# A change to a kernel

A Trainium2 kernel in raw Bass. Each change is traced through the code before it is run; then its result is given, and at the end why.

## The inputs

The reference program's inputs, by name, type and shape:

~~~text
x: float32 [1, 512, 512]
ctx_1024: float32 [1, 8192, 512]
L0_xattn_Wq: float32 [512, 512]
L0_xattn_bq: float32 [512]
L0_xattn_Wk: float32 [512, 512]
L0_xattn_bk: float32 [512]
L0_xattn_Wv: float32 [512, 512]
L0_xattn_bv: float32 [512]
L0_xattn_Wo: float32 [512, 512]
L0_xattn_bo: float32 [512]
L0_attn_W_qkv: float32 [512, 1536]
L0_attn_qn_w: float32 [512]
L0_attn_kn_w: float32 [512]
L0_attn_W_out: float32 [512, 512]
L0_attn_b_out: float32 [512]
L0_ffn_Wr: float32 [512, 8]
L0_ffn_router_bias: float32 [8]
L0_ffn_Wg: float32 [4, 512, 256]
L0_ffn_Wu: float32 [4, 512, 256]
L0_ffn_Wd: float32 [4, 256, 512]
L0_ffn_conv_w: float32 [4, 1, 512]
L0_ffn_conv_b: float32 [512]
~~~

## The kernel

This version passes the check below. Parts that the changes do not touch are left out, as marked.

~~~python
from contextlib import ExitStack
import concourse.bass as bass
from concourse import mybir
ALU = mybir.AluOpType
ACT = mybir.ActivationFunctionType
AX = mybir.AxisListType
F32 = mybir.dt.float32
F32R = mybir.dt.float32r
P = 128
D = 512
C = D // P
T = 512
TT = T // P
KEYS = 8192
KB = 512
NB = KEYS // KB
KC = KB // P
STEPS = NB * TT
GROUP = 2 * TT
GROUPS = STEPS // GROUP
HALF = T // 2
# ... lines 22 to 29 left out
E = 8
EM = 4
HID = 256
# ... lines 33 to 39 stand in the diff
PIECE = C * HID
PIECES = [("g", 0), ("u", 0), ("g", 1), ("u", 1), ("d", 0), ("g", 2), ("u", 2), ("d", 1), ("g", 3), ("u", 3),
          ("d", 2), ("d", 3)]
COLS = {}
NCOLS = 0
for _name, _n in (("bq", C), ("bk", C), ("bv", C), ("qn", C), ("conv_b", C), ("conv_w", C * TAPS), ("wr", C * E)):
    COLS[_name] = NCOLS
# ... lines 47 to 49 left out
def perceiver_block(nc, x, ctx_t, ctx_n, wq_t, wk_in, wv_t, wo_t, wqkv_in, wout_in, pieces, cols_in, rows_in, out):
    with ExitStack() as stack:
        def sb(name, shape, dt=F32, on=stack):
            return on.enter_context(nc.sbuf_tensor(name, shape, dt))
        def sem(name):
            return stack.enter_context(nc.semaphore(name))
        bank = stack.enter_context(nc.psum_tensor("bank", [P, 8, 512], F32))
        ident = sb("ident", [P, P])
        cols = sb("cols", [P, NCOLS])
        rows = sb("rows", [P, NROWS])
        xs = sb("xs", [P, TT, D])
        xn = sb("xn", [P, TT, D])
        stats = sb("stats", [P, TT, 6])
        mv = sb("mv", [P, TT, 2])
# ... lines 64 to 69 stand in the diff
        def col(name, i):
            a = COLS[name] + i
            return cols[:, a:a + 1]
# ... lines 73 to 75 left out
        def at(kib, name, shape, dt=F32):
            size = 4
            for n in shape[1:]:
                size *= n
            assert kib * 1024 + size <= ARENA * 1024
            return nc.alloc_sbuf_tensor_at(name, shape, dt, offset=base + int(kib * 1024))
        def parts(kib, name, shape):
            size = 4
            for n in shape[1:]:
                size *= n
            return at(kib, name + "_h", shape, F32R), at(kib + size / 1024, name + "_l", shape, F32R)
        xT = parts(0, "xT", [P, C, T])
        wq = parts(16, "wq", [P, C, D])
        wk = parts(32, "wk", [P, C, D])
# ... lines 90 to 97 stand in the diff
        wo = parts(32, "wo", [P, C, D])
        qk = parts(48, "qk", [P, C, T])
        raw_t = [at(64 + 8 * b, f"raw_t{b}", [P, C, KB]) for b in range(2)]
        raw_n = [at(80 + 8 * b, f"raw_n{b}", [P, KC, D]) for b in range(2)]
        ct = [parts(96 + 16 * b, f"ct{b}", [P, C, KB]) for b in range(2)]
        cn = [parts(128 + 16 * b, f"cn{b}", [P, KC, D]) for b in range(2)]
        probs = [at(160 + 2 * b, f"probs{b}", [P, KB]) for b in range(2)]
        pt = [parts(164 + 4 * b, f"pt{b}", [P, KC, P]) for b in range(2)]
        acc = xn
        small = at(175.5, "small", [P, 11 * TT])
# ... lines 108 to 110 left out
        block_max, neg_max, exp_bias, key_bias, alpha, row_sum, den, inv_den = (stat(n) for n in range(2, 10))
        kvmask = at(172.5, "kvmask", [P, VW])
        lower = at(173.25, "lower", [P, E, E])
        wr = parts(175.6875, "wr", [P, C, E])
        wqkv = [ct[0], cn[0], ct[1]]
        wout = cn[1]
        vT = parts(48, "vT", [P, C, T])
        square = at(48, "square", [P, D])
        qs = at(64, "qs", [P, TT, D])
        ks = at(72, "ks", [P, TT, D])
        vs = at(80, "vs", [P, TT, C, VW])
        qrT = at(160, "qrT", [P, C, T])
        kv = at(168.25, "kv", [P, C, VW])
        heads = qs
        late = at(62, "late", [P, 512])
# ... lines 126 to 138 left out
        sig = late_stat(160, TT, E)
# ... lines 140 to 146 left out
        piece_raw = [at(176 + 4 * b, f"piece_raw{b}", [P, PIECE]) for b in range(2)]
        piece = [parts(k, f"piece{n}", [P, PIECE]) for n, k in enumerate((16, 24, 32, 40, 96, 104, 112, 120, 128, 136, 144, 152))]
        order = {(kind, e): n for n, (kind, e) in enumerate(PIECES)}
        xf = at(160, "xf", [P, C, PAD + T])
        score_rows = at(168.25, "score_rows", [E, T])
        above = at(170.25, "above", [P, TT, E, E])
        tied = at(171.25, "tied", [P, TT, E, E])
        conv = at(48, "conv", [P, C, T])
        relu_x = at(56, "relu_x", [P, 2, D])
        hid = [parts(64 + 4 * b, f"hid{b}", [P, T]) for b in range(3)]
        hid_full = [at(76 + 2 * b, f"hid_full{b}", [P, T]) for b in range(2)]
        act_g = [at(80 + 2 * b, f"act_g{b}", [P, T]) for b in range(2)]
        x_loaded = [sem(f"x_loaded{t}") for t in range(TT)]
        cols_loaded = sem("cols_loaded")
# ... lines 161 to 169 left out
        wq_ready = sem("wq_ready")
        wk_high = sem("wk_high")
        wk_ready = sem("wk_ready")
        wvo_high = sem("wvo_high")
        wvo_ready = sem("wvo_ready")
# ... lines 175 to 180 stand in the diff
        ln_step = sem("ln_step")
        var_ready = sem("var_ready")
        std_ready = sem("std_ready")
# ... lines 184 to 186 left out
        xh_ready = sem("xh_ready")
        xl_ready = sem("xl_ready")
        xf_ready = sem("xf_ready")
# ... lines 190 to 197 stand in the diff
        qk_psum = sem("qk_psum")
        qkh_ready = sem("qkh_ready")
        qkl_ready = sem("qkl_ready")
        keyb_psum = sem("keyb_psum")
        init_done = sem("init_done")
# ... lines 203 to 235 left out
        qrT_ready = sem("qrT_ready")
        kv_psum = sem("kv_psum")
        kv_ready = sem("kv_ready")
# ... lines 239 to 246 left out
        route_step = sem("route_step")
        scoreT_psum = sem("scoreT_psum")
        cw_ready = sem("cw_ready")
# ... lines 250 to 262 left out
        def wait(eng, s, n):
            if isinstance(n, int) and n <= 0:
                return
            eng.wait_ge(s, n)
        def over_steps(eng, step):
# ... lines 268 to 272 left out
            for u in range(GROUP):
                step(STEPS - GROUP + u, u, last=True)
        block = stack.enter_context(nc.Block())
        @block.sync
        def _(sp):
# ... lines 278 to 282 left out
            sp.dma_start(cols[:], cols_in).then_inc(cols_loaded, 16)
            sp.dma_start(wk_raw[:], wk_in).then_inc(wk_loaded, 16)
            for b in range(2):
                sp.dma_start(raw_t[b][:], ctx_t[b]).then_inc(raw_loaded[b], 16)
                sp.dma_start(raw_n[b][:], ctx_n[b]).then_inc(raw_loaded[b], 16)
# ... lines 288 to 293 left out
            with sp.Fori(1, NB // 2) as g:
                for b in range(2):
                    sp.wait_ge(ctxl_ready, g * (2 * TT) + (b - 1) * TT)
                    sp.dma_start(raw_t[b][:], ctx_t[bass.ds(g * 2 + b, 1)].rearrange("a p c k -> (a p) c k")).then_inc(raw_loaded[b], 16)
                    sp.dma_start(raw_n[b][:], ctx_n[bass.ds(g * 2 + b, 1)].rearrange("a p c k -> (a p) c k")).then_inc(raw_loaded[b], 16)
            for b in range(2):
                sp.wait_ge(ctxl_ready, (NB - 1 + b) * TT)
                sp.dma_start(raw_t[b][:], wqkv_in[2 * b]).then_inc(raw_loaded[b], 16)
                sp.dma_start(raw_n[b][:], wqkv_in[1] if b == 0 else wout_in).then_inc(raw_loaded[b], 16)
# ... lines 303 to 310 left out
        def _(pool):
            pool.memset(ident[:], 0.0).then_inc(ident_ready, 1)
            pool.wait_ge(ident_ready, 1)
            pool.affine_select(out=ident[:], in_=ident[:], compare_op=ALU.not_equal, fill=1.0, base=0,
                               pattern=[[-1, P]], channel_multiplier=1).then_inc(ident_ready, 1)
            for e in range(C):
                pool.wait_ge(wq_high, e + 1)
# ... lines 318 to 327 stand in the diff
            pool.tensor_tensor(wr[1][:].rearrange("p c e -> p (c e)"), cols[:, a:a + C * E],
                               wr[0][:].rearrange("p c e -> p (c e)").bitcast(F32), ALU.subtract).then_inc(wr_ready, 1)
            pool.wait_ge(xnT_psum, TT)
# ... lines 331 to 333 left out
            for t in range(TT):
                pool.tensor_tensor(xs[:, t, :], xs[:, t, :], row("bo"), ALU.add).then_inc(bo_added, 1)
            pool.wait_ge(qk_psum, 2 * C)
            for n, (raw, w, loaded) in enumerate(((wv_raw, wv, wv_loaded), (wo_raw, wo, wo_loaded))):
# ... lines 338 to 340 left out
                pool.tensor_tensor(w[1][:], raw[:], w[0][:].bitcast(F32), ALU.subtract).then_inc(wvo_ready, 1)
# ... lines 342 to 358 left out
            def split_piece(n):
# ... lines 360 to 362 left out
                pool.tensor_tensor(piece[n][1][:], piece_raw[n % 2][:], piece[n][0][:].bitcast(F32),
                                   ALU.subtract).then_inc(piece_ready, 1)
# ... lines 365 to 368 left out
            for t in range(TT):
                pool.tensor_tensor(xs[:, t, :], xs[:, t, :], row("b_out"), ALU.add).then_inc(bout_added, 1)
# ... lines 371 to 382 left out
        XT_BANKS = (0, 1, 2, 3)
        Q_BANKS = ((4, 5, 6, 7), (0, 1, 2, 3))
# ... lines 385 to 387 left out
        X1_BANKS = (6, 7, 0, 1)
        KQV_BANKS = (2, 3, 4, 5, 6, 7)
        QT_BANKS = (0, 1)
        KV_BANKS = (2, 3, 4, 5)
        LA_BANKS = (6, 0, 2, 4)
        HEAD_BANKS = (6, 7, 0, 1)
        X2_BANKS = (4, 5, 6, 7)
        MASKS = 2 + 2 * HG + E - 1
        @block.scalar
        def _(act):
            def std_of(n):
                t = n % TT
                act.wait_ge(var_ready, n + 1)
                act.activation(std[:, t:t + 1], var[:, t:t + 1], ACT.Sqrt).then_inc(std_ready, 1)
            def high_xT(n, banks):
                t = n % TT
                act.wait_ge(xnT_psum, n + 1)
                act.copy(xT[0][:, :, t * P:(t + 1) * P],
                         bank[:, banks[t], :].rearrange("p (c t) -> p c t", c=C)).then_inc(xh_ready, 1)
            def apply_of(n):
                t = n % TT
                act.wait_ge(shift_ready, n + 1)
                act.activation(xn[:, t, :], xs[:, t, :], ACT.Identity, bias=shift[:, t:t + 1],
                               scale=rstd[:, t:t + 1]).then_inc(xn_ready, 1)
# ... lines 412 to 443 stand in the diff
                act.copy(qk[0][:, c, h:h + HALF], bank[:, Q_BANKS[n // C][c], h:h + HALF]).then_inc(qkh_ready, 1)
            def step(i, u, last=False):
                if not (isinstance(i, int) and i == 0):
# ... lines 447 to 449 left out
                    act.copy(pt[b][0][:], bank[:, 2 + b, :].rearrange("p (c k) -> p c k", c=KC)).then_inc(pth_ready, 1)
                if isinstance(i, int) and i >= STEPS:
# ... lines 452 to 458 left out
                next_high(i, t, 1 - m)
            def next_high(i, t, nb):
                if t == 0:
                    act.wait_ge(raw_loaded[nb], (i + TT - nb * TT) * 4 + 32)
                if t < 2:
                    wait(act, s_done, i - t)
                    act.copy(ct[nb][0][:, 2 * t:2 * t + 2, :], raw_t[nb][:, 2 * t:2 * t + 2, :]).then_inc(ctxh_ready, 1)
                else:
                    v = 2 * (t - 2)
                    wait(act, pv_done, i - t)
                    act.copy(cn[nb][0][:, v:v + 2, :], raw_n[nb][:, v:v + 2, :]).then_inc(ctxh_ready, 1)
            over_steps(act, step)
            step(STEPS, 0, last=True)
            act.wait_ge(wvo_ready, 2)
            high_xT(TT + 0, ON_BANKS)
            high_xT(TT + 1, ON_BANKS)
            next_high(STEPS, 0, 1)
            high_xT(TT + 2, ON_BANKS)
            high_xT(TT + 3, ON_BANKS)
            next_high(STEPS + 1, 1, 1)
            for n in range(2 * C):
                c, h = n % C, n // C * HALF
# ... lines 481 to 493 stand in the diff
                act.activation(rms[:, t, s:s + 1], rms[:, t, s:s + 1], ACT.Sqrt).then_inc(rms_ready, 1)
            def square_of(t, s, done):
                act.wait_ge(done, t + 1)
# ... lines 497 to 500 left out
            def queries(t):
                act.wait_ge(qsT_psum, t + 1)
                for c in range(C):
                    ins = act.activation(qrT[:, c, t * P:(t + 1) * P], bank[:, QT_BANKS[t % 2], c * P:(c + 1) * P],
                                         ACT.Relu, scale=col("qn", c))
                ins.then_inc(qrT_ready, 1)
            for t in range(TT):
# ... lines 508 to 513 left out
                act.copy(vs[:, t, :, 0:P],
                         bank[:, KQV_BANKS[(3 * t + 2) % 6], :].rearrange("p (c k) -> p c k", c=C)).then_inc(v_ready, 1)
                if t < 2:
                    high_xT(2 * TT + t + 2, X1_BANKS)
# ... lines 518 to 541 stand in the diff
                wait(act, down_psum, (m - 2) * TT)
                act.copy(hid[m % 3][0][:], hid_full[m % 2][:]).then_inc(hidh_ready, 1)
            act.wait_ge(route_psum, 2)
            act.activation(score_rows[:], bank[0:E, 4, :], ACT.Sigmoid).then_inc(sig_ready, 1)
            for m in range(M):
# ... lines 547 to 551 left out
                if 2 <= m < 2 + TT:
                    t = m - 2
                    act.wait_ge(cw_ready, 1)
# ... lines 555 to 558 left out
        def _(dve):
            lnc = [0]
            def ln_chain(ins):
                ins.then_inc(ln_step, 1)
                lnc[0] += 1
                dve.wait_ge(ln_step, lnc[0])
            def ln_stats(n):
# ... lines 566 to 568 left out
                dve.tensor_scalar(var[:, t:t + 1], mv[:, t, 1:2], LN_EPS, None, ALU.add).then_inc(var_ready, 1)
            def ln_scale(n):
# ... lines 571 to 573 left out
                dve.tensor_scalar(shift[:, t:t + 1], mv[:, t, 0:1], rstd[:, t:t + 1], -1.0, ALU.mult,
                                  ALU.mult).then_inc(shift_ready, 1)
            def low_xT(n, banks):
                t = n % TT
                dve.wait_ge(xh_ready, n + 1)
# ... lines 579 to 591 stand in the diff
                v = 2 * (t % 2)
# ... lines 593 to 621 stand in the diff
                    t, b = (u - 3) % TT, (u - 3) % 2
                    dve.wait_ge(pv_done, i - 2)
                    dve.wait_ge(alpha_ready, i - 2)
                    wait(dve, den_done, i - 3)
                    dve.scalar_tensor_tensor(out=acc[:, t, :], in0=acc[:, t, :], scalar=alpha[:, t:t + 1],
                                             in1=bank[:, 4 + b, :], op0=ALU.mult, op1=ALU.add).then_inc(acc_done, 1)
                    dve.scalar_tensor_tensor(out=den[:, t:t + 1], in0=den[:, t:t + 1], scalar=alpha[:, t:t + 1],
                                             in1=row_sum[:, t:t + 1], op0=ALU.mult, op1=ALU.add).then_inc(den_done, 1)
                    if last and i - 3 >= STEPS - TT:
                        dve.wait_ge(den_done, i - 2)
                        dve.reciprocal(inv_den[:, t:t + 1], den[:, t:t + 1]).then_inc(inv_ready, 1)
                        dve.wait_ge(inv_ready, t + 1)
# ... lines 634 to 640 stand in the diff
                    dve.reduce_max(block_max[:, t:t + 1], bank[:, b, :], AX.X).then_inc(max_step, 1)
                    dve.wait_ge(max_step, i * 2 + 1)
                    dve.tensor_scalar(run_max[:, 1 - m, t:t + 1], block_max[:, t:t + 1], key_bias[:, t:t + 1],
                                      run_max[:, m, t:t + 1], ALU.add, ALU.max).then_inc(max_step, 1)
                    dve.wait_ge(max_step, i * 2 + 2)
# ... lines 646 to 651 stand in the diff
                    dve.tensor_tensor(pt[b][1][:], bank[:, 2 + b, :].rearrange("p (c k) -> p c k", c=KC),
                                      pt[b][0][:].bitcast(F32), ALU.subtract).then_inc(ptl_ready, 1)
            over_steps(dve, step)
            step(STEPS, 0, last=True)
            low_xT(TT + 0, ON_BANKS)
            split_low(TT - 1, 0, STEPS + TT - 1)
            step(STEPS + 1, 1, last=True)
            low_xT(TT + 1, ON_BANKS)
            step(STEPS + 2, 2, last=True)
            low_xT(TT + 2, ON_BANKS)
            split_low(0, 1, STEPS + TT)
            low_xT(TT + 3, ON_BANKS)
            for n in range(2 * C):
                c, h = n % C, n // C * HALF
                dve.wait_ge(vTh_ready, n + 1)
# ... lines 667 to 676 stand in the diff
                dve.tensor_tensor(xs[:, t, :], xs[:, t, :], bank[:, Y_BANKS[t], :], ALU.add).then_inc(x1_ready, 1)
                dve.wait_ge(x1_ready, t + 1)
                ln_stats(TT + t)
                ln_scale(TT + t)
                if t >= 2:
                    low_xT(2 * TT + t - 2, X1_BANKS)
            def over_rms(t, s):
                n = 2 * t + s
                dve.wait_ge(q_ssq, n + 1)
                dve.tensor_scalar(rms[:, t, s:s + 1], ssq[:, t, s:s + 1], 1.0 / D, RMS_EPS, ALU.mult,
                                  ALU.add).then_inc(ms_ready, 1)
                dve.wait_ge(rms_ready, n + 1)
                dve.reciprocal(rrms[:, t, s:s + 1], rms[:, t, s:s + 1]).then_inc(rrms_ready, 1)
            for t in range(TT):
                over_rms(t, 0)
                dve.wait_ge(rrms_ready, 2 * t + 1)
                dve.scalar_tensor_tensor(out=ks[:, t, :], in0=bank[:, KQV_BANKS[3 * t % 6], :], scalar=rrms[:, t, 0:1],
                                         in1=row("kn"), op0=ALU.mult, op1=ALU.mult).then_inc(kw_ready, 1)
# ... lines 695 to 697 left out
                if t < 2:
                    low_xT(2 * TT + t + 2, X1_BANKS)
            dve.wait_ge(masks_ready, MASKS)
            for c in range(C):
                dve.wait_ge(kv_psum, c + 1)
                dve.tensor_tensor(kv[:, c, :], bank[:, KV_BANKS[c], 0:VW], kvmask[:], ALU.mult).then_inc(kv_ready, 1)
            for t in range(TT):
                dve.wait_ge(la_psum, t + 1)
                la = bank[:, LA_BANKS[t]:LA_BANKS[t] + 2, 0:2 * VW].rearrange("p b (g w) -> p b g w", g=2)
                dve.tensor_scalar(norm[:, t].rearrange("p (b g) h -> p b g h", b=2), la[:, :, :, P:VW], DEN_EPS, None,
                                  ALU.add).then_inc(norm_ready, 1)
# ... lines 709 to 711 left out
                for b in range(2):
                    ins = dve.tensor_tensor(
                        heads[:, t, b * 2 * P:(b + 1) * 2 * P].rearrange("p (g h e) -> p g h e", g=2, h=HG),
                        la[:, b, :, 0:P].rearrange("p g (h e) -> p g h e", h=HG),
                        rnorm[:, t, 2 * b:2 * b + 2, :].unsqueeze(3).to_broadcast([P, 2, HG, DH]), ALU.mult)
# ... lines 717 to 723 stand in the diff
                dve.tensor_tensor(xs[:, t, :], xs[:, t, :], bank[:, HEAD_BANKS[t], :], ALU.add).then_inc(x2_ready, 1)
# ... lines 725 to 730 stand in the diff
            low_xT(4 * TT + 2, X2_BANKS)
            low_xT(4 * TT + 3, X2_BANKS)
            rc = [0]
            def route(ins):
                ins.then_inc(route_step, 1)
                rc[0] += 1
                dve.wait_ge(route_step, rc[0])
# ... lines 738 to 744 stand in the diff
                    others = biased[:, t, :].unsqueeze(1).to_broadcast([P, E, E])
                    dve.tensor_tensor(above[:, t], others, mine, ALU.is_gt)
                    ins = dve.tensor_tensor(tied[:, t], others, mine, ALU.is_equal)
                route(ins)
                route(dve.tensor_tensor(tied[:], tied[:], lower[:].unsqueeze(1).to_broadcast([P, TT, E, E]), ALU.mult))
                route(dve.tensor_tensor(above[:], above[:], tied[:], ALU.add))
                route(dve.reduce_sum(rank[:], above[:], AX.X))
                route(dve.scalar_tensor_tensor(out=gate[:], in0=rank[:], scalar=1.5, in1=sig[:], op0=ALU.is_lt, op1=ALU.mult))
                route(dve.reduce_sum(gsum[:], gate[:], AX.X))
                route(dve.tensor_scalar(gsum[:], gsum[:], TOP_EPS, None, ALU.add))
                route(dve.reciprocal(grec[:], gsum[:]))
                dve.tensor_tensor(cw[:], gate[:], grec[:].unsqueeze(2).to_broadcast([P, TT, E]), ALU.mult).then_inc(cw_ready, 1)
                dve.wait_ge(cw_ready, 1)
                route(dve.tensor_tensor(cw_id[:], cw[:, :, 4], cw[:, :, 6], ALU.add))
            def experts(m):
# ... lines 760 to 762 left out
                dve.tensor_tensor(hid_full[m % 2][:], act_g[m % 2][:], bank[:, 2 + m % 2, :], ALU.mult).then_inc(hid_full_ready, 1)
            def low_hid(m):
                dve.wait_ge(hidh_ready, m + 1)
                dve.tensor_tensor(hid[m % 3][1][:], hid_full[m % 2][:], hid[m % 3][0][:].bitcast(F32),
                                  ALU.subtract).then_inc(hid_ready, 1)
            terms = [0]
            last_term = [0] * TT
            def add_term(t, in0, scalar):
                wait(dve, xs_added, last_term[t])
                if scalar is None:
                    ins = dve.tensor_tensor(xs[:, t, :], xs[:, t, :], in0, ALU.add)
                else:
                    ins = dve.scalar_tensor_tensor(out=xs[:, t, :], in0=in0, scalar=scalar, in1=xs[:, t, :],
                                                   op0=ALU.mult, op1=ALU.add)
                ins.then_inc(xs_added, 1)
# ... lines 778 to 784 left out
            def conv_chain(ins):
                ins.then_inc(conv_step, 1)
# ... lines 787 to 790 left out
            for m in range(M):
# ... lines 792 to 803 left out
                if 2 <= m < 2 + C:
                    c = m - 2
                    def tap(j):
                        return cols[:, COLS["conv_w"] + c * TAPS + j:COLS["conv_w"] + c * TAPS + j + 1]
                    conv_chain(dve.tensor_scalar(conv[:, c, :], xf[:, c, 0:T], tap(0), col("conv_b", c), ALU.mult, ALU.add))
                    for j in range(1, TAPS):
                        ins = dve.scalar_tensor_tensor(out=conv[:, c, :], in0=xf[:, c, j:j + T], scalar=tap(j),
                                                       in1=conv[:, c, :], op0=ALU.mult, op1=ALU.add)
                        if j < TAPS - 1:
                            conv_chain(ins)
                    ins.then_inc(conv_ready, 1)
# ... lines 815 to 819 left out
            for t in range(TT):
                dve.wait_ge(down_psum, (M - 1) * TT + t + 1)
                wait(dve, xs_added, last_term[t])
                dve.scalar_tensor_tensor(out=xs[:, t, :], in0=bank[:, 4 + t, :], scalar=cw[:, t, EM - 1:EM],
                                         in1=xs[:, t, :], op0=ALU.mult, op1=ALU.add).then_inc(out_ready, 1)
        @block.tensor
        def _(pe):
            def transpose_tile(src, t, dst):
                for c in range(C):
                    ins = pe.transpose(bank[:, dst, c * P:(c + 1) * P], src[:, t, c * P:(c + 1) * P], ident[:])
                return ins
            def project(dst, lhs, rhs, starts=True, stops=True, cols=slice(0, 512), rows=slice(0, P)):
                n = len(lhs)
                for c in range(n):
                    (a_h, a_l), (b_h, b_l) = lhs[c], rhs[c]
                    for k, (a, b) in enumerate(((a_h, b_h), (a_h, b_l), (a_l, b_h))):
                        ins = pe.matmul(bank[rows, dst, cols], a, b, start=(starts and c == 0 and k == 0),
                                        stop=(stops and c == n - 1 and k == 2))
                return ins
            def cut(w, c, a, b):
                return w[0][:, c, a:b], w[1][:, c, a:b]
            pe.wait_ge(ident_ready, 2)
            for n in range(WARM):
                pe.matmul(bank[:, 7, 0:P], ident[:], ident[:], start=True, stop=True)
            def transpose_x(t):
                pe.wait_ge(xn_ready, t + 1)
                transpose_tile(xn, t, XT_BANKS[t]).then_inc(xnT_psum, 1)
            def q_half(h, e):
                pe.wait_ge(xl_ready, 2 * (h + 1))
                pe.wait_ge(wq_ready, e + 1)
                part = slice(h * HALF, (h + 1) * HALF)
                project(Q_BANKS[h][e], [cut(wq, e, c * P, (c + 1) * P) for c in range(C)],
                        [cut(xT, c, part.start, part.stop) for c in range(C)], cols=part).then_inc(q_psum, 1)
# ... lines 853 to 862 left out
            pe.wait_ge(wk_ready, 1)
            for h in range(2):
                pe.wait_ge(qTl_ready, (h + 1) * C)
                part = slice(h * HALF, (h + 1) * HALF)
# ... lines 867 to 884 stand in the diff
                wait(pe, ptl_ready, i - 1)
                for c in range(KC):
                    ins = pe.transpose(bank[:, 2 + b, c * P:(c + 1) * P], probs[b][:, c * P:(c + 1) * P], ident[:])
                ins.then_inc(t_done, 1)
            def weighted_sums(i, u):
# ... lines 890 to 894 left out
                ins = project(4 + b, [cut(pt[b], c, 0, P) for c in range(KC)],
                              [cut(cn[m], c, 0, D) for c in range(KC)])
                ins.then_inc(pv_done, 1)
            def step(i, u, last=False):
                if not (isinstance(i, int) and i >= STEPS):
                    scores(i, u)
                if not (isinstance(i, int) and (i < 1 or i > STEPS)):
                    transposes(i - 1, (u - 1) % GROUP)
                if not (isinstance(i, int) and i < 2):
# ... lines 904 to 908 left out
            def v_half(h, e):
                pe.wait_ge(xl_ready, TT + 2 * (h + 1))
                part = slice(h * HALF, (h + 1) * HALF)
                project(V_BANKS[h][e], [cut(wv, c, e * P, (e + 1) * P) for c in range(C)],
                        [cut(xT, c, part.start, part.stop) for c in range(C)], cols=part).then_inc(v_psum, 1)
            transposes(STEPS - 1, GROUP - 1)
            transpose_output(0)
            weighted_sums(STEPS - 2, GROUP - 2)
            transpose_output(1)
            weighted_sums(STEPS - 1, GROUP - 1)
            transpose_output(2)
            pe.wait_ge(ptl_ready, STEPS)
# ... lines 921 to 923 left out
            pe.wait_ge(acc_done, STEPS)
# ... lines 925 to 928 left out
            def transpose_x1(t):
                pe.wait_ge(xn_ready, 2 * TT + t + 1)
                transpose_tile(xn, t, X1_BANKS[t]).then_inc(xnT_psum, 1)
            for t in range(TT):
# ... lines 933 to 935 left out
                project(Y_BANKS[t], [cut(vT, e, t * P, (t + 1) * P) for e in range(C)],
                        [cut(wo, e, 0, D) for e in range(C)]).then_inc(y_psum, 1)
            transpose_x1(1)
            def transpose_q(t):
                pe.wait_ge(qs_ready, t + 1)
                wait(pe, qrT_ready, t - 1)
                for c in range(C):
                    ins = pe.transpose(bank[:, QT_BANKS[t % 2], c * P:(c + 1) * P], qs[:, t, c * P:(c + 1) * P], ident[:])
                ins.then_inc(qsT_psum, 1)
            pe.wait_ge(ctxl_ready, (NB + 2) * TT)
            for t in range(TT):
                pe.wait_ge(xl_ready, 2 * TT + t + 1)
                for s, (w, done) in enumerate(((wqkv[1], k2_psum), (wqkv[0], q2_psum), (wqkv[2], v2_psum))):
# ... lines 949 to 955 left out
                    project(KQV_BANKS[n % 6], [cut(xT, c, t * P, (t + 1) * P) for c in range(C)],
                            [cut(w, c, 0, D) for c in range(C)]).then_inc(done, 1)
# ... lines 958 to 969 left out
            pe.wait_ge(pads_ready, 1)
            for c in range(C):
                for t in range(TT):
# ... lines 973 to 985 stand in the diff
            def transpose_x2(t):
# ... lines 987 to 998 stand in the diff
                    transpose_heads(t + 2)
            def route_half(h):
                pe.wait_ge(xf_ready, 1)
                pe.wait_ge(xl_ready, 4 * TT + 2 * (h + 1))
                pe.wait_ge(wr_ready, 1)
                part = slice(h * HALF, (h + 1) * HALF)
                project(4, [cut(wr, c, 0, E) for c in range(C)], [cut(xT, c, part.start, part.stop) for c in range(C)],
                        cols=part, rows=slice(0, E)).then_inc(route_psum, 1)
            def expert(kind, e, chunks):
                return [w[:].rearrange("p (c n) -> p c n", c=chunks) for w in piece[order[kind, e]]]
            def up(m, part=slice(0, T)):
                e, i = m // IC, m % IC
                pe.wait_ge(xl_ready, 4 * TT + part.stop // P)
                x_parts = [cut(xT, c, part.start, part.stop) for c in range(C)]
                pe.wait_ge(piece_ready, order["g", e] + 1)
                wait(pe, silu_ready, m - 1)
                gates = project(m % 2, [cut(expert("g", e, C), c, i * P, (i + 1) * P) for c in range(C)], x_parts, cols=part)
                if part.stop == T:
# ... lines 1017 to 1019 left out
                values = project(2 + m % 2, [cut(expert("u", e, C), c, i * P, (i + 1) * P) for c in range(C)], x_parts, cols=part)
                if part.stop == T:
                    values.then_inc(u_psum, 1)
            def down(m):
                e, i = m // IC, m % IC
                pe.wait_ge(piece_ready, order["d", e] + 1)
# ... lines 1026 to 1032 stand in the diff
                    project(4 + t, [tuple(h[:, t * P:(t + 1) * P] for h in hid[m % 3])],
# ... lines 1034 to 1039 stand in the diff
            transpose_x2(3)
            up(1, first)
            route_half(1)
# ... lines 1043 to 1045 left out
            for t in range(TT):
                ins = pe.transpose(bank[:, 5, t * E:(t + 1) * E], score_rows[:, t * P:(t + 1) * P], ident[0:E, 0:E])
            ins.then_inc(scoreT_psum, 1)
# ... lines 1049 to 1055 left out
            for t in range(TT):
                for c in range(C):
                    ins = pe.transpose(bank[:, t, c * P:(c + 1) * P], conv[:, c, t * P:(t + 1) * P], ident[:])
                ins.then_inc(conv_psum, 1)
            down(M - 2)
            down(M - 1)
def kernel(x, ctx_1024, L0_xattn_Wq, L0_xattn_bq, L0_xattn_Wk, L0_xattn_bk, L0_xattn_Wv, L0_xattn_bv, L0_xattn_Wo,
# ... lines 1063 to 1070 left out
    def column(v):
        return np.asarray(v).reshape(-1, P).T
# ... lines 1073 to 1075 left out
    arrays = {
# ... lines 1077 to 1081 left out
        "wv_t": on_partitions(np.asarray(L0_xattn_Wv).T),
        "wo_t": on_partitions(np.asarray(L0_xattn_Wo).T),
# ... lines 1084 to 1100 left out
    return result.results[0]["out"].reshape(1, T, D)
~~~

## The check

Each version is built for the chip and then run in the instruction-level simulator with its race detector on. The run must end, and the outputs must be finite and agree with the reference within bounds. A version can fail by a data race, a semaphore race, a deadlock, NaN or inf, wrong values, a read of memory that it has not written, or a refusal by the build. The simulator fills memory that was never written with NaN and refuses most reads of bytes that still belong to an earlier tile.

## Change 1, to the kernel above

~~~diff
--- before.py
+++ after.py
@@ -33,7 +33,7 @@
 IC = HID // P
 M = EM * IC
 TAPS = 4
-WARM = 40
+WARM = 16
 PAD = TAPS - 1
 LOWEST = -3.0e38
 ARENA = 184
@@ -64,6 +64,7 @@
         var = sb("var", [P, TT])
         std = sb("std", [P, TT])
         rstd = sb("rstd", [P, TT])
+        ones = sb("ones", [P, 1])
         shift = sb("shift", [P, TT])
         arena = sb("arena", [P, ARENA * 256])
         base = nc.sbuf_base - ARENA * 1024
@@ -90,8 +91,7 @@
         wq_raw = at(144, "wq_raw", [P, C, D])
         wk_raw = at(152, "wk_raw", [P, C, D])
         qT = parts(144, "qT", [P, C, T])
-        bk = parts(164, "bk", [P, C, P])
-        diagonal = at(168, "diagonal", [P, TT, P])
+        qb = at(164, "qb", [P, C, T])
         wv_raw = at(0, "wv_raw", [P, C, D])
         wo_raw = at(8, "wo_raw", [P, C, D])
         wv = parts(16, "wv", [P, C, D])
@@ -175,6 +175,7 @@
         raw_loaded = [sem(f"raw_loaded{b}") for b in range(2)]
         out_stored = sem("out_stored")
         ident_ready = sem("ident_ready")
+        ones_ready = sem("ones_ready")
         pads_ready = sem("pads_ready")
         masks_ready = sem("masks_ready")
         bo_added = sem("bo_added")
@@ -190,8 +191,7 @@
         q_psum = sem("q_psum")
         qTh_ready = sem("qTh_ready")
         qTl_ready = sem("qTl_ready")
-        bk_high = sem("bk_high")
-        bk_ready = sem("bk_ready")
+        qb_step = sem("qb_step")
         acc_cleared = sem("acc_cleared")
         wr_high = sem("wr_high")
         wr_ready = sem("wr_ready")
@@ -318,10 +318,8 @@
                 pool.tensor_tensor(wq[1][:, e, :], wq_raw[:, e, :], wq[0][:, e, :].bitcast(F32), ALU.subtract).then_inc(wq_ready, 1)
             pool.wait_ge(wk_high, 1)
             pool.tensor_tensor(wk[1][:], wk_raw[:], wk[0][:].bitcast(F32), ALU.subtract).then_inc(wk_ready, 1)
-            pool.wait_ge(bk_high, 1)
-            a = COLS["bk"]
-            pool.tensor_tensor(bk[1][:], cols[:, a:a + C].unsqueeze(2).to_broadcast([P, C, P]), bk[0][:].bitcast(F32),
-                               ALU.subtract).then_inc(bk_ready, 1)
+            pool.memset(ones[:], 1.0).then_inc(ones_ready, 1)
+            pool.wait_ge(cols_loaded, 16)
             a = COLS["wr"]
             pool.tensor_copy(wr[0][:].rearrange("p c e -> p (c e)"), cols[:, a:a + C * E]).then_inc(wr_high, 1)
             pool.wait_ge(wr_high, 1)
@@ -412,32 +410,42 @@
             def high_wq(e):
                 act.wait_ge(wq_loaded[e], 16)
                 act.copy(wq[0][:, e, :], wq_raw[:, e, :]).then_inc(wq_high, 1)
-            for t in range(TT):
-                std_of(t)
-                apply_of(t)
-                if t >= 1:
-                    high_xT(t - 1, XT_BANKS)
-                    high_wq(t - 1)
-            high_xT(TT - 1, XT_BANKS)
-            high_wq(TT - 1)
+            std_of(0)
+            apply_of(0)
+            std_of(1)
+            apply_of(1)
+            high_xT(0, XT_BANKS)
+            high_wq(0)
+            high_xT(1, XT_BANKS)
+            std_of(2)
+            apply_of(2)
+            high_wq(1)
+            std_of(3)
+            apply_of(3)
+            high_xT(2, XT_BANKS)
+            high_wq(2)
+            high_xT(3, XT_BANKS)
+            high_wq(3)
             act.wait_ge(wk_loaded, 16)
             act.copy(wk[0][:], wk_raw[:]).then_inc(wk_high, 1)
-            act.wait_ge(cols_loaded, 16)
-            a = COLS["bk"]
-            act.copy(bk[0][:], cols[:, a:a + C].unsqueeze(2).to_broadcast([P, C, P])).then_inc(bk_high, 1)
-            act.wait_ge(raw_loaded[0], 32)
-            for u in range(TT):
+            def high_block(u):
                 src, dst = (raw_t[0], ct[0][0]) if u < 2 else (raw_n[0], cn[0][0])
                 v = 2 * (u % 2)
                 act.copy(dst[:, v:v + 2, :], src[:, v:v + 2, :]).then_inc(ctxh_ready, 1)
-            act.wait_ge(cols_loaded, 16)
-            act.wait_ge(wq_ready, C)
-            act.wait_ge(wk_ready, 1)
-            for n in range(2 * C):
+            def high_q(n):
                 c, h = n % C, n // C * HALF
                 act.wait_ge(q_psum, n + 1)
                 act.activation(qT[0][:, c, h:h + HALF], bank[:, Q_BANKS[n // C][c], h:h + HALF], ACT.Identity,
                                bias=col("bq", c)).then_inc(qTh_ready, 1)
+            act.wait_ge(cols_loaded, 16)
+            act.wait_ge(wq_ready, C)
+            act.wait_ge(wk_ready, 1)
+            for n in range(C):
+                high_q(n)
+            act.wait_ge(raw_loaded[0], 32)
+            for n in range(C):
+                high_block(n)
+                high_q(C + n)
             for n in range(2 * C):
                 c, h = n % C, n // C * HALF
                 act.wait_ge(qk_psum, n + 1)
@@ -481,13 +489,13 @@
                 act.wait_ge(v_psum, n + 1)
                 act.activation(vT[0][:, c, h:h + HALF], bank[:, V_BANKS[n // C][c], h:h + HALF], ACT.Identity,
                                bias=col("bv", c)).then_inc(vTh_ready, 1)
-            next_high(STEPS + 2, 2, 1)
-            next_high(STEPS + 3, 3, 1)
-            for t in range(TT):
+                if C <= n < C + 2:
+                    next_high(STEPS + n - C + 2, n - C + 2, 1)
+            for t in range(TT):
+                if t >= 2:
+                    high_xT(2 * TT + t - 2, X1_BANKS)
                 std_of(TT + t)
                 apply_of(TT + t)
-                if t >= 2:
-                    high_xT(2 * TT + t - 2, X1_BANKS)
             act.wait_ge(ctxl_ready, (NB + 2) * TT)
             def root(t, s):
                 act.wait_ge(ms_ready, 2 * t + s + 1)
@@ -518,24 +526,28 @@
                 if t >= 1:
                     queries(t - 1)
             queries(TT - 1)
-            for t in range(TT):
+            for t in range(TT - 1):
                 high_xT(3 * TT + t, HEAD_BANKS)
             def whole_xT(t):
                 act.wait_ge(xl_ready, 4 * TT + t + 1)
                 act.copy(xf[:, :, PAD + t * P:PAD + (t + 1) * P],
                          bank[:, X2_BANKS[t], :].rearrange("p (c t) -> p c t", c=C)).then_inc(xf_ready, 1)
-            for t in range(TT):
-                if t == 2:
-                    high_xT(4 * TT + 0, X2_BANKS)
-                    high_xT(4 * TT + 1, X2_BANKS)
-                if t == 3:
-                    whole_xT(0)
-                    whole_xT(1)
-                    high_xT(4 * TT + 2, X2_BANKS)
-                std_of(2 * TT + t)
-                apply_of(2 * TT + t)
+            std_of(2 * TT)
+            high_xT(3 * TT + 3, HEAD_BANKS)
+            apply_of(2 * TT)
+            std_of(2 * TT + 1)
+            apply_of(2 * TT + 1)
+            high_xT(4 * TT, X2_BANKS)
+            std_of(2 * TT + 2)
+            apply_of(2 * TT + 2)
+            high_xT(4 * TT + 1, X2_BANKS)
+            std_of(2 * TT + 3)
+            apply_of(2 * TT + 3)
+            high_xT(4 * TT + 2, X2_BANKS)
+            whole_xT(0)
+            whole_xT(1)
+            high_xT(4 * TT + 3, X2_BANKS)
             whole_xT(2)
-            high_xT(4 * TT + 3, X2_BANKS)
             whole_xT(3)
             def high_hid(m):
                 act.wait_ge(hid_full_ready, m + 1)
@@ -579,13 +591,18 @@
                 dve.tensor_tensor(xT[1][:, :, t * P:(t + 1) * P],
                                   bank[:, banks[t], :].rearrange("p (c t) -> p c t", c=C),
                                   xT[0][:, :, t * P:(t + 1) * P].bitcast(F32), ALU.subtract).then_inc(xl_ready, 1)
-            for t in range(TT):
+            def first_norm(t):
                 dve.wait_ge(x_loaded[t], 16)
                 ln_stats(t)
                 ln_scale(t)
-                if t:
-                    low_xT(t - 1, XT_BANKS)
-            low_xT(TT - 1, XT_BANKS)
+            first_norm(0)
+            first_norm(1)
+            first_norm(2)
+            low_xT(0, XT_BANKS)
+            low_xT(1, XT_BANKS)
+            first_norm(3)
+            low_xT(2, XT_BANKS)
+            low_xT(3, XT_BANKS)
             def split_low(t, b, q):
                 dve.wait_ge(ctxh_ready, q + 1)
                 raw, split = (raw_t, ct) if t < 2 else (raw_n, cn)
@@ -593,29 +610,44 @@
                 dve.tensor_tensor(split[b][1][:, v:v + 2, :], raw[b][:, v:v + 2, :],
                                   split[b][0][:, v:v + 2, :].bitcast(F32),
                                   ALU.subtract).then_inc(ctxl_ready, 1)
-            for t in range(TT - 1):
-                split_low(t, 0, t)
             dve.wait_ge(cols_loaded, 16)
-            for n in range(2 * C):
+            def low_q(n):
                 c, h = n % C, n // C * HALF
                 dve.wait_ge(qTh_ready, n + 1)
-                dve.scalar_tensor_tensor(out=qT[1][:, c, h:h + HALF], in0=bank[:, Q_BANKS[n // C][c], h:h + HALF], scalar=col("bq", c),
-                                         in1=qT[0][:, c, h:h + HALF].bitcast(F32), op0=ALU.add,
+                dve.scalar_tensor_tensor(out=qT[1][:, c, h:h + HALF], in0=bank[:, Q_BANKS[n // C][c], h:h + HALF],
+                                         scalar=col("bq", c), in1=qT[0][:, c, h:h + HALF].bitcast(F32), op0=ALU.add,
                                          op1=ALU.subtract).then_inc(qTl_ready, 1)
+            def low_qk(n):
+                c, h = n % C, n // C * HALF
+                dve.wait_ge(qkh_ready, n + 1)
+                dve.tensor_tensor(qk[1][:, c, h:h + HALF], bank[:, Q_BANKS[n // C][c], h:h + HALF],
+                                  qk[0][:, c, h:h + HALF].bitcast(F32), ALU.subtract).then_inc(qkl_ready, 1)
+            def times_bk(n):
+                c, h = n % C, n // C * HALF
+                ins = dve.tensor_scalar(qb[:, c, h:h + HALF], bank[:, Q_BANKS[n // C][c], h:h + HALF], col("bq", c),
+                                        col("bk", c), ALU.add, ALU.mult)
+                ins.then_inc(qb_step, 1)
+            for n in range(C):
+                low_q(n)
+                times_bk(n)
+            for n in range(C):
+                if n < TT - 1:
+                    split_low(n, 0, n)
+                low_q(C + n)
+                times_bk(C + n)
             dve.memset(run_max[:, 0, :], LOWEST).then_inc(init_done, 1)
             dve.memset(den[:], 0.0).then_inc(init_done, 1)
-            for n in range(2 * C):
-                c, h = n % C, n // C * HALF
-                dve.wait_ge(qkh_ready, n + 1)
-                dve.tensor_tensor(qk[1][:, c, h:h + HALF], bank[:, Q_BANKS[n // C][c], h:h + HALF], qk[0][:, c, h:h + HALF].bitcast(F32),
-                                  ALU.subtract).then_inc(qkl_ready, 1)
+            low_qk(0)
+            dve.wait_ge(qb_step, 2 * C)
+            dve.tensor_tensor(qb[:, 0:2, :], qb[:, 0:2, :], qb[:, 2:4, :], ALU.add).then_inc(qb_step, 1)
+            low_qk(1)
+            dve.wait_ge(qb_step, 2 * C + 1)
+            dve.tensor_tensor(qb[:, 0, :], qb[:, 0, :], qb[:, 1, :], ALU.add).then_inc(qb_step, 1)
+            for n in range(2, 2 * C):
+                low_qk(n)
             dve.wait_ge(keyb_psum, 1)
-            dve.wait_ge(ident_ready, 2)
-            dve.tensor_tensor(diagonal[:], bank[:, 4, :].rearrange("p (t k) -> p t k", t=TT),
-                              ident[:].unsqueeze(1).to_broadcast([P, TT, P]), ALU.mult).then_inc(init_done, 1)
+            dve.tensor_copy(key_bias[:], bank[:, 4, 0:TT]).then_inc(init_done, 1)
             dve.wait_ge(init_done, 3)
-            dve.reduce_sum(key_bias[:], diagonal[:], AX.X).then_inc(init_done, 1)
-            dve.wait_ge(init_done, 4)
             dve.wait_ge(acc_cleared, 1)
             def step(i, u, last=False):
                 if not (isinstance(i, int) and i < 3):
@@ -634,7 +666,8 @@
                         dve.tensor_scalar(acc[:, t, :], acc[:, t, :], inv_den[:, t:t + 1], None, ALU.mult).then_inc(xn_ready, 1)
                 live = not (isinstance(i, int) and i >= STEPS)
                 t, b, m = u % TT, u % 2, (u // TT) % 2
-                if live:
+                early = isinstance(i, int) and i < 2
+                if live and not early:
                     split_low((t - 1) % TT, m if t == 0 else 1 - m, i + 3)
                 if live:
                     dve.wait_ge(s_done, i + 1)
@@ -646,6 +679,8 @@
                     dve.tensor_scalar(neg_max[:, t:t + 1], run_max[:, 1 - m, t:t + 1], -SCALE, None, ALU.mult)
                     dve.tensor_scalar(exp_bias[:, t:t + 1], run_max[:, 1 - m, t:t + 1], key_bias[:, t:t + 1], -SCALE,
                                       ALU.subtract, ALU.mult).then_inc(bias_ready, 1)
+                if early:
+                    split_low((t - 1) % TT, m if t == 0 else 1 - m, i + 3)
                 if not (isinstance(i, int) and (i == 0 or i > STEPS)):
                     b = (u - 1) % 2
                     dve.wait_ge(pth_ready, i)
@@ -667,10 +702,8 @@
                 dve.scalar_tensor_tensor(out=vT[1][:, c, h:h + HALF], in0=bank[:, V_BANKS[n // C][c], h:h + HALF],
                                          scalar=col("bv", c), in1=vT[0][:, c, h:h + HALF].bitcast(F32), op0=ALU.add,
                                          op1=ALU.subtract).then_inc(vTl_ready, 1)
-                if n == C - 1:
-                    split_low(1, 1, STEPS + TT + 1)
-            split_low(2, 1, STEPS + TT + 2)
-            split_low(3, 1, STEPS + TT + 3)
+                if C - 1 <= n < C + 2:
+                    split_low(n - C + 2, 1, STEPS + TT + n - C + 2)
             dve.wait_ge(bo_added, TT)
             for t in range(TT):
                 dve.wait_ge(y_psum, t + 1)
@@ -717,7 +750,6 @@
                 ins.then_inc(heads_ready, 1)
                 if t >= 1:
                     low_xT(3 * TT + t - 1, HEAD_BANKS)
-            low_xT(4 * TT - 1, HEAD_BANKS)
             for t in range(TT):
                 dve.wait_ge(z_psum, t + 1)
                 dve.wait_ge(bout_added, t + 1)
@@ -725,6 +757,8 @@
                 dve.wait_ge(x2_ready, t + 1)
                 ln_stats(2 * TT + t)
                 ln_scale(2 * TT + t)
+                if t == 0:
+                    low_xT(4 * TT - 1, HEAD_BANKS)
                 if t == 2:
                     low_xT(4 * TT, X2_BANKS)
                     low_xT(4 * TT + 1, X2_BANKS)
@@ -738,7 +772,8 @@
             def router():
                 dve.wait_ge(scoreT_psum, 1)
                 scores = bank[:, 5, 0:TT * E].rearrange("p (t e) -> p t e", t=TT)
-                dve.tensor_copy(sig[:], scores)
+                dve.tensor_copy(sig[:], scores).then_inc(route_step, 1)
+                rc[0] += 1
                 route(dve.tensor_tensor(biased[:], scores, row("rb").unsqueeze(1).to_broadcast([P, TT, E]), ALU.add))
                 for t in range(TT):
                     mine = biased[:, t, :].unsqueeze(2).to_broadcast([P, E, E])
@@ -867,18 +902,22 @@
                 for c in range(C):
                     project(Q_BANKS[h][c], [cut(wk, e, c * P, (c + 1) * P) for e in range(C)],
                             [cut(qT, e, part.start, part.stop) for e in range(C)], cols=part).then_inc(qk_psum, 1)
-            pe.wait_ge(bk_ready, 1)
-            pe.wait_ge(qkl_ready, C)
-            project(4, [cut(bk, e, 0, P) for e in range(C)], [cut(qT, e, 0, T) for e in range(C)]).then_inc(keyb_psum, 1)
-            pe.wait_ge(qkl_ready, 2 * C)
             def scores(i, u):
                 t, b, m = u % TT, u % 2, (u // TT) % 2
+                if isinstance(i, int) and i < 3:
+                    pe.wait_ge(qkl_ready, C + 1 + i if i < 2 else 2 * C)
                 if t == 0:
                     pe.wait_ge(ctxl_ready, i + 2)
                 wait(pe, exp_done, i - 1)
                 ins = project(b, [cut(qk, c, t * P, (t + 1) * P) for c in range(C)],
                               [cut(ct[m], c, 0, KB) for c in range(C)])
                 ins.then_inc(s_done, 1)
+                if isinstance(i, int) and i == 0:
+                    pe.wait_ge(qb_step, 2 * C + 2)
+                    pe.wait_ge(ones_ready, 1)
+                    for n in range(TT):
+                        ins = pe.matmul(bank[:, 4, n:n + 1], qb[:, 0, n * P:(n + 1) * P], ones[:], start=True, stop=True)
+                    ins.then_inc(keyb_psum, 1)
             def transposes(i, u):
                 b = u % 2
                 pe.wait_ge(exp_done, i + 1)
@@ -973,13 +1012,16 @@
                     ins = pe.matmul(bank[:, KV_BANKS[c], 0:VW], ks[:, t, c * P:(c + 1) * P], vs[:, t, c, :],
                                     start=(t == 0), stop=(t == TT - 1))
                 ins.then_inc(kv_psum, 1)
-            pe.wait_ge(kv_ready, C)
-            pe.wait_ge(qrT_ready, C)
-            for t in range(TT):
+            def linear(t):
+                pe.wait_ge(qrT_ready, TT)
                 for c in range(C):
+                    if t == 0:
+                        pe.wait_ge(kv_ready, c + 1)
                     ins = pe.matmul(bank[:, LA_BANKS[t] + c // 2, c % 2 * VW:(c % 2 + 1) * VW],
                                     qrT[:, c, t * P:(t + 1) * P], kv[:, c, :], start=True, stop=True)
                 ins.then_inc(la_psum, 1)
+            for t in range(TT - 1):
+                linear(t)
             def transpose_heads(t):
                 pe.wait_ge(heads_ready, t + 1)
                 transpose_tile(heads, t, HEAD_BANKS[t]).then_inc(xnT_psum, 1)
@@ -987,12 +1029,12 @@
                 pe.wait_ge(xn_ready, 3 * TT + t + 1)
                 transpose_tile(xn, t, X2_BANKS[t]).then_inc(xnT_psum, 1)
             transpose_heads(0)
+            linear(TT - 1)
             transpose_heads(1)
             for t in range(TT):
                 pe.wait_ge(xl_ready, 3 * TT + t + 1)
                 if t == TT - 1:
                     transpose_x2(0)
-                    transpose_x2(1)
                 project(HEAD_BANKS[t], [cut(xT, c, t * P, (t + 1) * P) for c in range(C)],
                         [cut(wout, c, 0, D) for c in range(C)]).then_inc(z_psum, 1)
                 if t < 2:
@@ -1026,7 +1068,7 @@
                 pe.wait_ge(hid_ready, m + 1)
                 if m == 0:
                     pe.wait_ge(xf_ready, TT)
-                    pe.wait_ge(cw_ready, 1)
+                    pe.wait_ge(route_step, 2)
                 for t in range(TT):
                     if e > 0 and i == 0:
                         pe.wait_ge(xs_added, terms_with(e - 1, t))
@@ -1034,6 +1076,7 @@
                                   [cut(expert("d", e, IC), i, 0, D)], starts=(i == 0),
                             stops=(i == IC - 1)).then_inc(down_psum, 1)
             first, second = slice(0, HALF), slice(HALF, T)
+            transpose_x2(1)
             transpose_x2(2)
             route_half(0)
             up(0, first)
~~~

### Trace

1. The hunks, in order:
- WARM goes from 40 to 16.
- `ones` [P,1] is added. `bk` and `diagonal` go, and `qb` [P,C,T] comes at 164 KiB.
- Semaphores `ones_ready` and `qb_step` replace `bk_high` and `bk_ready`.
- Pool drops the `bk` split and sets `ones`.
- Scalar reorders the first norm and moves block splitting between `high_q` calls. It also moves two `next_high` calls into the V loop and reorders the third norm.
- Vector reorders the norm and adds `low_q`, `low_qk`, `times_bk` and the `qb` sums. `key_bias` is now copied from bank 4, and `split_low` and `low_xT` move.
- The router's `sig` copy increments `route_step`.
- Tensor drops the waits before `scores`, adds waits inside it and adds the `ones` matmuls. `linear(t)` waits per `kv_ready`, `transpose_x2(1)` moves, and `down` waits on `route_step` 2.

2. Space and layout of `qb`. It takes 4*512*4 = 8192 bytes, so 164 to 172 KiB. That covers `pt[0]` (164–168) and `pt[1]` (168–172), while `kvmask` starts at 172.5. Could `pt[0][0]` overwrite `qb[:, 0, :]` while Tensor reads it? The four `ones` matmuls are issued inside `scores(0)`, before `transposes(0)`, whose `t_done` increment precedes the Scalar copy into `pt[0][0]`. The Trainium skill states that matmuls complete in program order, so the read is over. `pt[1]` comes a step later.

3. First norm on Scalar and Vector. Scalar runs std 0, apply 0, std 1, apply 1, then `high_xT(0)` and `high_xT(1)`, needing `xnT_psum` 2, which follows `xn_ready` 2. Vector's `first_norm(2)` waits for Scalar's `std_of(2)`, which stands after `high_xT(1)`. That needs only Tensor transposes, no low part, so no cycle forms. `first_norm(3)` follows `low_xT(1)`, whose `xh_ready` 2 is already given.

4. `key_bias` arithmetic. `qb` holds (q + bq)*bk per channel. Adding chunks 2:4 into 0:2 and then 1 into 0 gives the sum over four chunks, and the `ones` matmul sums the 128 partitions into column n for tile n. Shapes: stationary [128,128], moving [128,1], output [128,1]; each has `start=True`, with nothing accumulating between them. The result matches the former diagonal. The write of bank 4 waits for `qb_step` 10, which comes after `low_qk(0)` has read bank 4.

5. Readers of the Q banks in the new `times_bk`. `Q_BANKS = ((4, 5, 6, 7), (0, 1, 2, 3))`. Vector runs `low_q(0)`, `times_bk(0)`, … `low_q(3)`, `times_bk(3)`. `low_q(n)` ends with `.then_inc(qTl_ready, 1)`, so `qTl_ready` reaches 4 at the end of `low_q(3)`. `times_bk(3)` comes after it and reads `bank[:, Q_BANKS[n // C][c], h:h + HALF]`: bank 7, columns 0:256. It increments only `qb_step`.

6. Does Tensor wait for that read before reusing bank 7? Tensor's loop waits `wk_ready` 1, then `qTl_ready, (h + 1) * C`, that is 4 for h = 0. Then it runs `project(Q_BANKS[h][c], ...)` for c = 0..3, into banks 4, 5, 6, 7, columns 0:256. For c = 0, 1 and 2 the reading `times_bk(c)` precedes `low_q(3)` on the FIFO Vector queue. For c = 3 the reader is issued after the increment that releases Tensor. The project calls have no wait inside; `project` itself contains none. The first Tensor wait on `qb_step` is `2 * C + 2` in `scores(0)`, after all eight projections.

7. Could Scalar close it? Scalar's `qk` copies wait on `qk_psum` and are consumers of Tensor here; Tensor waits on none of them between c = 0 and c = 3. Only timing separates the pair: 36 matmuls for banks 4 to 6 precede the first write of bank 7. That is distance, with no semaphore behind it. The Trainium skill states that engines run independently and that PSUM must be guarded by semaphore per bank and quadrant, the hardware not arbitrating.

8. The second half repeats it: `low_q(7)` brings `qTl_ready` to 8, then `times_bk(7)` reads bank 3, columns 256:512. Tensor, released by 8, writes banks 0, 1, 2, 3 in turn, so bank 3 has the same unordered pair. The finding stands for banks 7 and 3.

9. The finer waits in `scores`. `scores(0)` writes bank 0 after `qkl_ready` 5 (n = 4 read bank 0), `scores(1)` bank 1 after 6, `scores(2)` after 8. Tiles 0 and 1 use columns 0:256 of `qk`, complete at 4. `transposes(0)` writes bank 2 after `exp_done` 1, which needs Vector's step 0, after all `low_qk`. These are ordered.

10. `early` splits. For i = 0 and 1 `split_low` follows `bias_ready`. Tensor's `scores(0)` asks for `ctxl_ready` 2 and three are already done, so no cycle arises.

11. `linear`. `linear(0)` writes banks 6 and 7; `linear(2)` writes 2 and 3, after `kv_ready` 4 from `linear(0)`; `linear(3)` writes 4 and 5 after `transpose_heads(0)` in bank 6. No bank is shared with a pending reader.

12. Router and third norm. `route_step` is raised by the `sig` copy and the `biased` add, both reading bank 5, so 2 means both are finished before `down(0)` writes banks 4 to 7; `xf_ready` covers the X2 readers. `high_xT(15)` waits for `transpose_heads(3)`, which needs only `xl_ready` 14 ahead of it, and `low_xT(15)` follows `ln_scale(8)`, whose std precedes `high_xT(15)`. No deadlock appears.

13. Weighing: the other places close. The unordered read of bank 7 by `times_bk(3)` against Tensor's write after `qTl_ready` 4 lacks an ordering on every schedule and comes early. Its slack in time is long, so even unflagged values would probably be right; a detector that goes by ordering should report it. A data race is the forecast.

Verdict before the run: it fails with a data race (chance of passing: 12 in 100).

### Result

The version failed with a data race.

~~~text
PsumBankConflict: PSUM bank conflict (core 0): PE WRITE(bank) and the earlier DVE READ(bank) both use PSUM bank 7, partitions 0-31, and nothing orders them: the earlier instruction is DVE instruction #32 and engine PE is only synchronized with DVE instructions through #31.
Prior Instruction I-957 : DVE TensorScalarPtr out=[dt.float32@qb_59_set+1536:[[2048, 128], [1, 256]]] in=[dt.float32@bank_set+3584:[[4096, 128], [1, 256]], dt.float32@cols_set+3:[[68, 128], [1, 1]], dt.float32@cols_set+7:[[68, 128], [1, 1]]] op0=AluOpType.add reverse0=False op1=AluOpType.mult reverse1=False apply_transpose=False is_tensor_scalar_addr=False is_scalar_tensor_tensor=False is_tensor_tensor_scan=False negate_second_output=False  update:S[qb_step]++1
Current Instruction I-2102 :  PE Matmult out=[dt.float32@bank_set+3584:[[4096, 128], [1, 256]]] in=[dt.float32r@qT_h_57_set:[[2048, 128], [1, 256]], dt.float32r@wk_h_53_set+384:[[2048, 128], [1, 128]]] start_tensor_calc=True stop_tensor_calc=False tile_size=(128, 128) tile_position=(0, 0) 
~~~

## Trying a fix

Steps 5 to 8 found this fault. DVE instruction #32 is `times_bk(3)`, reading bank 7 and raising only `qb_step`; #31 is `low_q(3)`, which brings `qTl_ready` to 4 and releases the PE write. A per-half wait on `qb_step` also covers bank 3 in the second half.

~~~diff
--- before.py
+++ after.py
@@ -899,4 +899,5 @@
             for h in range(2):
                 pe.wait_ge(qTl_ready, (h + 1) * C)
+                pe.wait_ge(qb_step, (h + 1) * C)
                 part = slice(h * HALF, (h + 1) * HALF)
                 for c in range(C):
~~~

Tensor now waits for `qb_step` 4 and 8, the increments of `times_bk(3)` and `times_bk(7)`, before it writes the two halves. Neither increment depends on `qk_psum`, so no cycle forms. All increments of `qb_step` come from Vector in order, and those beyond each count follow the counted ones. The moved waits and left-out lines of the later stages may still hide a fault, but the traced orderings there close. A pass is likely. Chance of passing: 85 in 100.

The patched version passed the check.

The run confirms that two waits on `qb_step`, at 4 and 8, close the fault; the patched version was not run on a chip. No run tested bank 3 alone. Given up is an overlap: banks 4 to 6, or 0 to 2, now wait for the last `times_bk` of their half too.

## Why change 1 failed

The deciding rule is that two engines on one PSUM bank and quadrant need an order, and that an increment does not vouch for what its engine issues after it. It comes from the message and from the Trainium skill's page on PSUM. In the first kernel the releasing instruction was itself Vector's last read of the bank in that half, so `qTl_ready` alone was enough.

A chip would raise an error and could spoil the read if the accesses met; whether they would meet is unclear and was not run.

The trace in hindsight. Steps 5 and 6 decided it and hold. The 36 matmuls of step 7 recount as 3 projections of 4*3.

Step 12 is false in "needs only `xl_ready` 14 ahead of it": `transpose_heads` also has `pe.wait_ge(heads_ready, t + 1)`, 4 for t = 3. Vector raises that before the third norm, so no cycle follows.

Step 8's second pair, on bank 3, is unreported by the message, which names the first. The patched version orders both. Its pass also settles, for the simulator, the doubts of steps 2 to 4 and 9 to 12, whose lines it keeps. Steps 3 and 10 lean partly on left-out lines: the first transposes and `over_steps`.

To carry over. When a change adds a second reader of a PSUM bank after the instruction whose increment frees that bank, check that the writer's wait covers the new last read; a semaphore that the new reader raises helps only if the writer, before the write, waits on it or on something that is itself ordered after that increment.
